# A change to a kernel

A Trainium2 kernel in raw Bass. Each change is traced through the code before it is run; then its result is given, and at the end why.

## The inputs

From the reference program:

~~~python
kernel_name = 'mk_audio_tower_d2_tok_audfeat1024_r4_3ebbc2'
~~~

The reference program's inputs, by name, type and shape:

~~~text
x: float32 [64, 375, 256]
L0_tok_conv_w: float32 [256, 256, 2]
L0_tok_conv_b: float32 [256]
L0_tok_ln_gamma: float32 [256]
L0_tok_ln_beta: float32 [256]
L0_attn_qkv_proj: float32 [768, 256]
L0_attn_qkv_bias: float32 [768]
L0_attn_out_proj: float32 [256, 256]
L0_attn_out_bias: float32 [256]
L0_ffn_w_gate: float32 [704, 256]
L0_ffn_w_up: float32 [704, 256]
L0_ffn_w_down: float32 [256, 704]
L1_attn_omega: float32 [64, 64]
L1_attn_wq: float32 [1024, 256]
L1_attn_wk: float32 [1024, 256]
L1_attn_wv: float32 [1024, 256]
L1_attn_wo: float32 [256, 1024]
L1_attn_bo: float32 [256]
L1_ffn_ln_gamma: float32 [256]
L1_ffn_ln_beta: float32 [256]
L1_ffn_fc1_q: int32 [256, 1024]
L1_ffn_fc1_scales: float32 [2, 1024]
L1_ffn_fc1_bias: float32 [1024]
L1_ffn_fc2_q: int32 [1024, 256]
L1_ffn_fc2_scales: float32 [8, 256]
L1_ffn_fc2_bias: float32 [256]
~~~

## The kernel

This version passes the check below. Parts that the changes do not touch are left out, as marked.

~~~python
import numpy as np
from contextlib import ExitStack
import concourse.bass as bass
from concourse import mybir
fp32 = mybir.dt.float32
fp32r = mybir.dt.float32r
int32 = mybir.dt.int32
ALU = mybir.AluOpType
ACT = mybir.ActivationFunctionType
AX = mybir.AxisListType
BATCH, SEQ, DM = 64, 375, 256
TOK = (SEQ + 1) // 2
EPS = 1e-5
KC = DM // 128
# ... lines 15 to 47 left out
def wait_for(eng, sem, count, last, per=1):
# ... lines 49 to 53 left out
class Steps:
    def __init__(self, eng, sem, tile, per):
        self.eng, self.sem, self.base, self.n, self.per = eng, sem, tile * per, 0, per
    def add(self, instruction):
        instruction.then_inc(self.sem, 1)
        self.n += 1
    def wait(self):
        self.eng.wait_ge(self.sem, self.base + self.n)
# ... lines 62 to 69 left out
def fp4_amax(dve, st, x, small, rows, width):
    st.add(dve.tensor_reduce(small[:rows, 0, :width // BLOCK], blocks(x), AX.X, ALU.max, apply_absolute_value=True))
def fp4_inverse(dve, st, small, rows, width, gain=1.0):
    amax, scale, inv = (small[:rows, k, :width // BLOCK] for k in range(3))
    st.wait()
    st.add(dve.tensor_scalar(scale, amax, 1.0 / (6.0 * gain), 1e-12, ALU.mult, ALU.max))
    st.wait()
    st.add(dve.tensor_scalar(inv, scale, gain * NUDGE, None, ALU.mult))
    st.wait()
    st.add(dve.reciprocal(inv, inv))
# ... lines 80 to 86 left out
def fp4_round2(dve, st, v, m, out):
    st.add(dve.scalar_tensor_tensor(v, m, MAGIC, v, ALU.max, ALU.subtract))
    st.wait()
    st.add(dve.scalar_tensor_tensor(out, m, MAGIC, v, ALU.max, ALU.subtract))
# ... lines 91 to 94 left out
        ident = ctx.enter_context(nc.sbuf_tensor("ident", [128, 128], fp32))
        eps = ctx.enter_context(nc.sbuf_tensor("eps", [128, 4], fp32))
        exponent = ctx.enter_context(nc.sbuf_tensor("exponent", [128, 4], fp32))
        w1_memory = ctx.enter_context(ExitStack())
        w1 = {n: w1_memory.enter_context(nc.sbuf_tensor(n, s, fp32, side="right")) for n, s in (
            ("wq_sb", [128, KC, INNER]), ("wk_sb", [128, KC, INNER]), ("wv_sb", [128, KC, INNER]),
            ("wo_sb", [128, CH, DM]))}
        w1_loaded = ctx.enter_context(nc.semaphore("w1_loaded"))
        layer0(nc, x, conv_w, conv_b, tok_g, tok_b, qkv_w, q_b, k_b, v_b, out_w, out_b, gate_w, up_w, down_w,
               h2_dram, ident, eps, exponent, w1, w1_loaded, wq, wk, wv, wo)
        layer1(nc, omega, bo, ln_g, ln_b, fc1_q, fc1_s, fc1_b, fc2_q, fc2_s, fc2_b, h2_dram, out, ident,
               eps, exponent, w1, w1_memory, w1_loaded)
def row_bc(ap, rows):
    return ap.rearrange("(a n) -> a n", a=1).broadcast_to([rows, ap.shape[0]])
def layer0(nc, x, conv_w, conv_b, tok_g, tok_b, qkv_w, q_b, k_b, v_b, out_w, out_b, gate_w, up_w, down_w,
           h2_dram, ident, eps, exponent, w1, w1_loaded, wq, wk, wv, wo):
    with ExitStack() as ctx:
        def sb(name, shape, dt=fp32):
            return ctx.enter_context(nc.sbuf_tensor(name, shape, dt))
        def sem(name):
            return ctx.enter_context(nc.semaphore(name))
        conv_sb = sb("conv_sb", [128, 2 * KC, DM])
        q_sb, k_sb, v_sb = (sb(n, [128, KC, DM]) for n in ("q_sb", "k_sb", "v_sb"))
        outw_sb = sb("outw_sb", [128, KC, DM])
        gate_w0, up_w0 = (tuple(sb(f"{n}_{p}", [128, KC, F0], fp32r) for p in ("hi", "lo")) for n in ("gate", "up"))
        down_w0 = tuple(sb(f"down_{p}", [128, len(F0C), DM], fp32r) for p in ("hi", "lo"))
# ... lines 121 to 127 stand in the diff
        y0 = sb("y0", [128, DM])
        h0 = sb("h0", [128, DM])
        h0b = [sb(f"h0b{i}", [128, DM]) for i in range(2)]
# ... lines 131 to 137 stand in the diff
        PT = sb("PT_sb", [128, PAIRS, 128])
        rden = sb("rden", [128, H0])
        att = sb("att", [128, H0, D0])
        attT = sb("attT", [128, KC, 128])
        h1 = [sb(f"h1_{i}", [128, DM]) for i in range(2)]
        h1b = [sb(f"h1b{i}", [128, DM]) for i in range(2)]
        ln2 = sb("ln2", [128, DM])
        xq = sb("xq", [128, DM])
        xqT = sb("xqT_hi", [128, KC, 128], fp32r), sb("xqT_lo", [128, KC, 128], fp32r)
        tanh_g = sb("tanh_g", [128, GW])
        hh = sb("hh", [128, F0])
        hq = sb("hq", [128, F0])
        hqT = tuple(sb(f"hqT_{p}", [128, len(F0C), 128], fp32r) for p in ("hi", "lo"))
        h2 = [sb(f"h2_{i}", [128, DM]) for i in range(2)]
        binade = sb("binade", [128, F0])
        small = sb("small", [128, 3, 128])
        binade_x, small_x = sb("binade_x", [128, DM]), sb("small_x", [128, 3, DM // BLOCK])
        stats, moments, rstd = sb("stats", [128, 3, 6]), sb("moments", [128, 3, 2]), sb("rstd", [128, 3, 1])
        nbias = sb("nbias", [128, 3, 1])
        psum = [ctx.enter_context(nc.psum_tensor(f"bank{i}", [128, 512], fp32)) for i in range(2)]
        tp, cv = psum
        sc = ctx.enter_context(nc.psum_tensor("sc", [128, 2, 512], fp32))
        pt = ctx.enter_context(nc.psum_tensor("pt", [128, 2, 512], fp32))
        gu = ctx.enter_context(nc.psum_tensor("gu", [128, 2, 512], fp32))
        wconv, wsmall, wqkv, wout = sem("wconv"), sem("wsmall"), sem("wqkv"), sem("wout")
        wconst, vones, wfold, vbias = sem("wconst"), sem("vones"), sem("wfold"), sem("vbias")
        wconv_hi, wconv_lo = sem("wconv_hi"), sem("wconv_lo")
        wpad, wtrans, whigh, wlow, wdown = sem("wpad"), sem("wtrans"), sem("whigh"), sem("wlow"), sem("wdown")
        W = {n: {k: sem(f"{n}_{k}") for k in ("loaded", "scales", "scaled", "abs", "round", "ready")}
             for n in ("gate", "up", "down")}
        wraw = {"gate": sb("graw", [128, GROUPS, DM]), "up": sb("uraw", [128, GROUPS, DM]), "down": sb("draw", [128, KC, F0])}
        wflat = {n: t[:].rearrange("p j k -> p (j k)") for n, t in wraw.items()}
        width = {"gate": GROUPS * DM, "up": GROUPS * DM, "down": KC * F0}
        wsmall_t = {n: sb(f"{n}_small", [128, 3, width[n] // BLOCK]) for n in wraw}
        wmag = {n: sb(f"{n}_mag", [128, width[n]]) for n in wraw}
        LAST = F0 - 128 * (GROUPS - 1)
        S = {n: sem(n) for n in (
            "stats_seen", "scores_seen", "rs0", "rs1", "rs2", "x_loaded0", "x_loaded1", "x_high", "x_low", "conv_done", "y_step", "ln0", "gb_step", "st1",
            "ln1_ready", "ln1_transposed", "ln1T_copied", "qk_done", "v_done", "qk_copied", "vblk_ready",
            "scores_done", "shift_step", "probs_ready", "p_transposed", "PT_copied", "pv_done", "att_step",
# ... lines 178 to 184 stand in the diff
            return not isinstance(t, int) or 0 <= t - lag < TILES
        def wait(eng, name, count, per=1):
            wait_for(eng, S[name], count, TILES, per)
        def wait_step(eng, name, tile, per, k):
            if isinstance(tile, int) and not 0 <= tile < TILES:
                wait(eng, name, tile + 1, per)
            else:
                eng.wait_ge(S[name], tile * per + k)
        def bank_free(eng, t, prior, others):
            for name, tile, per, k in prior + (others if isinstance(t, int) else []):
                wait_step(eng, name, tile, per, k)
        def wait_stored(eng, name, t, par):
            if not isinstance(t, int) or t >= 0:
                eng.wait_ge(S[f"{name}{par}"], t * 16 + (32 - 16 * par))
        def slots(eng, slot, weights):
            first = 6
            last = first + (TILES - first) // 2 * 2 - 4
            for t in range(first):
                weights(t)
                slot(t, t % 2)
            with nc.Fori(first, last, 2, engines=(eng.engine,), hint_back_edge=True) as t:
                slot(t, 0)
                slot(t + 1, 1)
            for t in range(last, TILES + 4):
                slot(t, t % 2)
        with nc.Block() as block:
# ... lines 211 to 250 left out
                    wait_stored(sp, "h2_stored", TILES - 2 + (TILES + par) % 2, par)
            @block.tensor
            def _(pe):
                def transposes(dst, srcs, done):
                    for o, s in srcs:
                        w = s.shape[1]
                        last = pe.transpose(dst[0:w, o:o + 128], s, ident[:])
                    last.then_inc(S[done], 1)
                def v_product(t):
                    bank_free(pe, t, [("hh_step", t - 4, HH, HH)], [("vblk_ready", t - 2, 4, 4)])
                    wait(pe, "ln1T_copied", t)
                    for n in range(2):
                        for e in range(2):
                            for c in range(KC):
                                last = pe.matmul(gu[64 * e:64 * e + 64, 1, 128 * n:128 * (n + 1)],
                                                 ln1T[:, c, 64 * n:64 * n + 64], v_sb[:, c, 128 * e:128 * (e + 1)],
                                                 start=c == 0, stop=c == KC - 1)
                    last.then_inc(S["v_done"], 1)
                def conv(t, par):
                    bank_free(pe, t, [("h2_ready", t - 5, 1, 1)], [("h1_step", t - 3, H1S, 1), ("y_step", t - 1, YS, 1)])
                    wait(pe, "x_low", t + 1)
                    for c in range(2 * KC):
                        last = product3(pe, cv[:, 0:DM], [x[:, c, :] for x in xTs], [w[:, c, :] for w in conv_w0],
                                        c == 0, c == 2 * KC - 1)
                    last.then_inc(S["conv_done"], 1)
                def xq_transpose(t):
                    bank_free(pe, t, [("ln1T_copied", t - 1, 1, 1)],
                              [("attT_copied", t - 3, 1, 1), ("xqT_split", t - 4, 1, 1)])
                    wait(pe, "xq_ready", t - 2)
# ... lines 280 to 295 stand in the diff
                        last = product3(pe, gu[:, b, 0:GW], [x[:, c, :] for x in xqT],
                                        [x[:, c, r * GW:(r + 1) * GW] for x in w], c == 0, c == KC - 1)
                    last.then_inc(S[done], 1)
                def gate(t, r):
                    if isinstance(t, int) and t == 3 and r == 0:
                        pe.wait_ge(wlow, 8)
                    if r == 0:
                        bank_free(pe, t, [("qk_copied", t - 1, QK, QK)], [("hh_step", t - 4, HH, 3)])
                        wait(pe, "xqT_split", t - 2)
                    else:
                        wait_step(pe, "hh_step", t - 3, HH, 1)
                    half_product(0, gate_w0, r, "gate_done")
                def up(t, r):
                    if r == 0:
                        bank_free(pe, t, [("vblk_ready", t - 1, 4, 4)], [("hh_step", t - 4, HH, HH)])
                    else:
                        wait_step(pe, "hh_step", t - 3, HH, 2)
                    half_product(1, up_w0, r, "up_done")
                def att_transpose(t):
                    bank_free(pe, t, [("xqT_split", t - 3, 1, 1)],
                              [("ln1T_copied", t - 1, 1, 1), ("attT_copied", t - 3, 1, 1)])
                    wait(pe, "att_step", t - 1, ATT)
                    av = att[:].rearrange("p h d -> p (h d)")
                    transposes(tp, [(128 * c, av[:, 128 * c:128 * (c + 1)]) for c in range(KC)], "att_transposed")
                def hq_transpose(t):
                    if isinstance(t, int) and t == 4:
                        pe.wait_ge(wlow, 8 + 6)
                    bank_free(pe, t, [("PT_copied", t - 2, 1, 1)], [("hqT_split", t - 5, 2, 2)])
# ... lines 324 to 327 left out
                def outproj(t):
                    bank_free(pe, t, [("y_step", t, YS, 1)], [("h2_ready", t - 5, 1, 1), ("h1_step", t - 3, H1S, 1)])
# ... lines 330 to 333 left out
                def down(t):
                    bank_free(pe, t, [("h1_step", t - 2, H1S, 1)], [("y_step", t, YS, 1), ("h2_ready", t - 5, 1, 1)])
# ... lines 336 to 345 left out
                def p_transpose(t):
                    if isinstance(t, int) and t == 2:
                        pe.wait_ge(wlow, 8)
                    bank_free(pe, t, [("hqT_split", t - 4, 2, 2)], [("PT_copied", t - 2, 1, 1)])
                    wait(pe, "probs_ready", t)
# ... lines 351 to 353 left out
                    last.then_inc(S["p_transposed"], 1)
                def qk_product(t):
                    if isinstance(t, int) and t == 0:
                        value_bias()
                        pe.wait_ge(wqkv, 16 * 3)
                    bank_free(pe, t, [("hh_step", t - 3, HH, 3)], [("qk_copied", t - 1, QK, QK)])
                    wait(pe, "ln1T_copied", t + 1)
                    for w, o in ((q_sb, 0), (k_sb, 256)):
                        for m in range(KC):
                            for c in range(KC):
                                last = pe.matmul(gu[:, 0, o + 128 * m:o + 128 * (m + 1)], w[:, c, 128 * m:128 * (m + 1)],
                                                 ln1T[:, c, :], start=c == 0, stop=c == KC - 1)
                    last.then_inc(S["qk_done"], 1)
                def pv_product(t, par):
                    wait(pe, "PT_copied", t)
                    wait(pe, "vblk_ready", t, 4)
                    for r in range(2):
                        for c in range(KC):
                            for m in range(2):
                                i = 4 * c + 2 * r + m
                                for n in range(2):
                                    last = pe.matmul(sc[64 * n:64 * n + 64, 0, VW * i:VW * (i + 1)],
                                                     PT[:, 4 * r + 2 * c + m, 64 * n:64 * n + 64], vblk[par][:, i, n, :],
                                                     start=True, stop=True)
                    last.then_inc(S["pv_done"], 1)
                def slot(t, par):
                    if exists(t, 0):
                        conv(t, par)
                    if exists(t, 1):
                        v_product(t)
                    if exists(t, 3):
                        xq_transpose(t)
                    if exists(t, 1):
                        scores(t)
                    if isinstance(t, int) and t == 2:
                        weight_jobs("gate")
                    if isinstance(t, int) and t == 4:
                        down_jobs()
                    if exists(t, 3):
                        gate(t, 0)
                    if exists(t, 2):
                        att_transpose(t)
                    if exists(t, 4):
                        hq_transpose(t)
                    if exists(t, 3):
                        up(t, 0)
                    if exists(t, 2):
                        outproj(t)
                    if isinstance(t, int) and t == 2:
                        weight_jobs("up")
                    if exists(t, 3):
                        gate(t, 1)
                        up(t, 1)
                    if exists(t, 4):
                        down(t)
                    if exists(t, 0):
                        ln1_transpose(t)
                    if exists(t, 1):
                        p_transpose(t)
                    if exists(t, 0):
                        qk_product(t)
                    if exists(t, 1):
                        pv_product(t, 1 - par)
# ... lines 417 to 427 left out
                def value_bias():
                    pe.wait_ge(wfold, 4 + KC)
                    pe.wait_ge(wout, 32)
                    for c in range(KC):
                        last = pe.matmul(sc[:, 0, 0:DM], vb_wide[:, c, :], outw_sb[:, c, :], start=c == 0, stop=c == KC - 1)
                    last.then_inc(vbias, 1)
                def weight_jobs(n):
                    i = ("gate", "up").index(n)
                    pe.wait_ge(W[n]["ready"], 1)
                    pe.wait_ge(S["PT_copied"], 1)
                    for k in range(2 * KC):
                        if 4 * i + k >= 2:
                            pe.wait_ge(wlow, 4 * i + k - 1)
                        weight_rows(n, k // 2, k % 2)
                def down_jobs():
                    pe.wait_ge(W["down"]["ready"], 1)
                    pe.wait_ge(S["PT_copied"], 3)
                    for k in range(2 * KC):
                        c, h = k // 2, k % 2
                        if k >= 2:
                            pe.wait_ge(wlow, 8 + (2 * c - 1 if h == 0 else 3 * c))
                        for f, (b, w) in list(enumerate(F0C))[3 * h:3 * h + 3]:
                            last = pe.transpose(pt[0:w, h, 128 * (f - 3 * h):128 * (f - 3 * h + 1)],
                                                wraw["down"][:, c, b:b + w], ident[:])
                        last.then_inc(wtrans, 1)
                slots(pe, slot, weights)
            @block.scalar
            def _(act):
                def copy(dst, src, done):
                    act.activation(dst, src, ACT.Copy).then_inc(S[done], 1)
                def magnitude(dst, src, done):
                    act.activation(dst, src, ACT.Abs, scale=SLOPE).then_inc(S[done], 1)
                def q_copy(t):
                    for m in range(KC):
                        act.activation(qT[:, m, :], gu[:, 0, 128 * m:128 * (m + 1)], ACT.Identity,
                                       bias=qb_col[:, m:m + 1]).then_inc(S["qk_copied"], 1)
                def k_copy(t):
                    wait(act, "qk_done", t + 1)
# ... lines 466 to 472 stand in the diff
                    wait_step(act, "h1_step", t - 3, H1S, 1)
                    wait(act, "h2_ready", t - 4)
                    copy(h1b[par][:], h1[par][:], "h1b_ready")
                def v_copy(t, par):
                    wait(act, "v_done", t)
                    wait(act, "pv_done", t - 2)
                    for e in range(2):
                        p = slice(64 * e, 64 * e + 64)
                        for n in range(2):
                            c = e * (D0 + 1)
                            copy(vblk[par][p, :, n, c:c + D0],
                                 gu[p, 1, 128 * n:128 * (n + 1)].rearrange("p (i d) -> p i d", d=D0), "vblk_ready")
                def tanh(z, r):
                    wait_step(act, "gate_done", z, 2, r + 1)
                    if r == 0:
                        wait_step(act, "hh_step", z - 1, HH, 3)
                    else:
                        wait_step(act, "hh_step", z, HH, 1)
                    act.activation(tanh_g[:], gu[:, 0, 0:GW], ACT.Tanh, scale=0.5).then_inc(S["tanh_done"], 1)
                def att_copy(t):
                    wait(act, "att_transposed", t - 1)
                    wait(act, "outproj_done", t - 2)
                    copy(attT[:], tp[:, 0:256], "attT_copied")
                def exponentials(t):
                    wait(act, "shift_step", t, SHIFT)
                    act.activation(P[:], P[:], ACT.Exp, scale=SCALE0).then_inc(S["probs_ready"], 1)
# ... lines 499 to 510 left out
                def probs_copy(t):
                    wait(act, "p_transposed", t)
                    wait(act, "pv_done", t - 1)
                    copy(PT[:].rearrange("p i t -> p (i t)"), pt[:].rearrange("p a b -> p (a b)"), "PT_copied")
# ... lines 515 to 570 left out
                        weight_high("up")
                    if exists(t, 0):
                        ln1_normalize(t)
                    if exists(t, 2):
                        ln2_normalize(t, par)
                    if exists(t, 0):
                        ln1_copy(t)
                    if exists(t, 1):
                        probs_copy(t)
                    if exists(t, 3):
                        hq_magnitude(t)
                    if exists(t, 2):
                        xq_magnitude(t)
                    if exists(t, 0):
                        k_copy(t)
                        q_copy(t)
                    if isinstance(t, int) and t == 0:
                        weight_magnitude("up")
                    if isinstance(t, int) and t == 2:
                        weight_magnitude("down")
                def weight_magnitude(n):
                    act.wait_ge(W[n]["scaled"], 1)
                    act.activation(wmag[n][:], wflat[n], ACT.Abs, scale=SLOPE).then_inc(W[n]["abs"], 1)
                def weights(t):
                    if t == 0:
                        x_copy(0, 0)
# ... lines 597 to 603 stand in the diff
                    i = ("gate", "up").index(n)
                    for k in range(2 * KC):
                        c, h = k // 2, k % 2
                        act.wait_ge(wtrans, 4 * i + k + 1)
                        w = split(h)
                        copy_weight((gate_w0, up_w0)[i][0][:, c, w], pt[:, h, 0:w.stop - w.start])
                def down_copy():
                    for c in range(KC):
                        k = slice(128 * c, 128 * (c + 1))
                        for h in range(2):
                            act.wait_ge(wtrans, 8 + 2 * c + h + 1)
                            o = pt[:, h, 0:384].rearrange("p (f k) -> p f k", k=128)
                            n = 3 - h
                            act.activation(down_w0[0][:, 3 * h:3 * h + n, k], o[:, 0:n, :], ACT.Copy).then_inc(wdown, 1)
                        act.activation(down_w0[0][0:LAST, 5, k], o[0:LAST, 2, :], ACT.Copy).then_inc(wdown, 1)
                def copy_weight(dst, src):
                    act.activation(dst, src, ACT.Copy).then_inc(whigh, 1)
                slots(act, slot, weights)
            @block.vector
            def _(dve):
                def row_statistics(st, k, src):
                    st.wait()
                    st.add(dve.bn_stats(stats[:, k, :], src))
                def row_moments(st, k):
                    st.wait_alone(S["stats_seen"])
                    st.add(dve.bn_aggr(moments[:, k, :], stats[:, k, :]))
# ... lines 630 to 636 left out
                def conv_read(t):
                    wait(dve, "conv_done", t + 1)
                    wait(dve, "ln0", t)
                    st = Steps(dve, S["y_step"], t, YS)
                    st.add(dve.tensor_tensor(y0[:], cv[:, 0:DM], convb_bc[:], ALU.add))
                    return st
                def score_blocks():
                    return sc[:].rearrange("p c (h k) -> p (c h) k", k=64)
                def score_max(y):
                    wait(dve, "scores_done", y + 1)
                    st = Steps(dve, S["shift_step"], y, SHIFT)
                    st.add(dve.tensor_reduce(rowmax[:], score_blocks(), AX.X, ALU.max))
                    return st
                def score_shift(y, st):
                    wait(dve, "p_transposed", y)
                    st.wait()
                    st.add(dve.tensor_tensor(P[:], score_blocks(), rowmax[:].unsqueeze(2).broadcast_to([128, H0, 64]),
                                             ALU.subtract))
                    st.end()
                def glu_gate(z, r):
# ... lines 657 to 659 left out
                    dve.scalar_tensor_tensor(hh[:, r * GW:(r + 1) * GW], tanh_g[:], 1.0, gu[:, 0, 0:GW], ALU.add, ALU.mult)\
                        .then_inc(S["hh_step"], 1)
                def glu_up(z, r):
                    g = hh[:, r * GW:(r + 1) * GW]
                    wait_step(dve, "up_done", z, 2, r + 1)
                    dve.wait_ge(S["hh_step"], z * HH + (2 * r + 1))
                    dve.tensor_tensor(g, g, gu[:, 1, 0:GW], ALU.mult).then_inc(S["hh_step"], 1)
                def hq_scales(z):
                    wait(dve, "hq_ready", z)
                    wait(dve, "hh_step", z + 1, HH)
# ... lines 670 to 672 left out
                def h1_add(y, par):
# ... lines 674 to 676 left out
                    st = Steps(dve, S["h1_step"], y, H1S)
                    st.add(dve.tensor_tensor(h1[par][:], cv[:, 0:DM], h0b[par][:], ALU.add))
                    return st
                def h2_add(w, par):
# ... lines 681 to 683 left out
                    dve.tensor_tensor(h2[par][:], cv[:, 0:DM], h1b[par][:], ALU.add).then_inc(S["h2_ready"], 1)
# ... lines 685 to 692 left out
                def xq_scaled(st):
                    st.wait()
                    st.add(fp4_scaled(dve, ln2[:], ln2[:], small_x, 2, 128, DM))
# ... lines 696 to 700 left out
                def att_divide(y):
                    wait(dve, "pv_done", y + 1)
                    wait(dve, "att_transposed", y)
                    st = Steps(dve, S["att_step"], y, ATT)
                    o = sc[:, 0, 0:PAIRS * VW].rearrange("p (h d) -> p h d", d=D0 + 1)
                    st.add(dve.reciprocal(rden[:], o[:, :, D0]))
                    st.wait()
                    st.add(dve.tensor_tensor(att[:], o[:, :, 0:D0], rden[:].unsqueeze(2).broadcast_to([128, H0, D0]),
# ... lines 709 to 721 left out
                def ln0_statistics(t):
                    n_st = Steps(dve, S["st1"], t, ST1)
                    wait_step(dve, "gb_step", t, 3, 2)
                    n_st.add(dve.bn_stats(stats[:, 1, :], h0[:]))
                    return n_st
                def slot(t, par):
# ... lines 728 to 752 left out
                    if isinstance(t, int) and t == 0:
                        dve.wait_ge(wout, 32)
                        dve.wait_ge(vbias, 1)
                        dve.tensor_tensor(outb_bc[:], outb_bc[:], sc[:, 0, 0:DM], ALU.add).then_inc(wfold, 1)
# ... lines 757 to 790 left out
                    fp4_scales(dve, st, wflat[n], wsmall_t[n], 128, width[n])
                    st.end()
                def weight_round(n):
                    dve.wait_ge(W[n]["abs"], 1)
                    st = Steps(dve, W[n]["round"], 0, ROUND2_OPS)
                    fp4_round2(dve, st, wflat[n], wmag[n][:], wflat[n])
                    st.end()
                def weights(t):
                    if t == 0:
                        for n in ("gate", "up"):
                            dve.memset(wraw[n][LAST:128, GROUPS - 1, :], 0.0).then_inc(wpad, 1)
                        dve.wait_ge(wconst, 6)
                        for v in vblk:
                            for e in range(2):
                                for n in range(2):
                                    c = e * (D0 + 1) + D0
                                    dve.memset(v[64 * e:64 * e + 64, :, n, c:c + 1], 1.0).then_inc(vones, 1)
                        dve.wait_ge(wconst, 9)
                        dve.wait_ge(wconv, 16)
                        for kk in range(2):
                            for c in range(KC):
                                w = conv_sb[:, kk * KC + c, c * 128:(c + 1) * 128]
                                dve.scalar_tensor_tensor(w, ident[:], 0.5, w, ALU.mult, ALU.add).then_inc(wfold, 1)
                        dve.wait_ge(wfold, 4)
                        dve.wait_ge(wconv_hi, 1)
                        dve.tensor_tensor(conv_w0[1][:], conv_sb[:], conv_w0[0][:].bitcast(fp32), ALU.subtract)\
                            .then_inc(wconv_lo, 1)
# ... lines 818 to 825 stand in the diff
                        weight_scales("gate", 2)
                def weight_low(n):
                    i = ("gate", "up").index(n)
                    for k in range(2 * KC):
                        c, h = k // 2, k % 2
                        dve.wait_ge(whigh, 4 * i + k + 1)
                        w = split(h)
                        hi, lo = (x[:, c, w] for x in (gate_w0, up_w0)[i])
                        dve.tensor_tensor(lo, pt[:, h, 0:w.stop - w.start], hi.bitcast(fp32), ALU.subtract).then_inc(wlow, 1)
                def split(h):
                    return slice(384 * h, min(F0, 384 * (h + 1)))
                def down_low():
                    for c in range(KC):
                        k = slice(128 * c, 128 * (c + 1))
                        for h, p, g, count in ((0, 128, slice(0, 3), 1), (1, 128, slice(3, 5), 3), (1, LAST, slice(5, 6), 3)):
                            dve.wait_ge(wdown, 3 * c + count)
                            hi, lo = (x[0:p, g, k] for x in down_w0)
                            o = pt[0:p, h, 0:384].rearrange("p (f k) -> p f k", k=128)[:, g.start - 3 * h:g.stop - 3 * h, :]
                            dve.tensor_tensor(lo, o, hi.bitcast(fp32), ALU.subtract).then_inc(wlow, 1)
                slots(dve, slot, weights)
            @block.gpsimd
            def _(pool):
                def rsqrt(t, k):
                    name = f"rs{k}"
                    pool.tensor_tensor(rstd[:, k, :], moments[:, k, 1:2], eps[:, 0:1], ALU.add).then_inc(S[name], 1)
                    pool.tensor_scalar(nbias[:, k, :], moments[:, k, 0:1], -1.0, None, ALU.mult).then_inc(S[name], 1)
# ... lines 852 to 859 left out
                def slot(t, par):
# ... lines 861 to 863 left out
                    if exists(t, 1):
                        pool.wait_ge(S["gb_step"], 3 * (t - 1) + 2)
                        wait_step(pool, "h1_step", t - 3, H1S, 1)
                        pool.tensor_tensor(h0b[1 - par][:], h0[:], outb_bc[:], ALU.add).then_inc(S["gb_step"], 1)
                    if exists(t, 0):
                        wait(pool, "y_step", t + 1, YS)
# ... lines 870 to 873 left out
                        pool.tensor_tensor(h0[:], h0[:], tokb_bc[:], ALU.add).then_inc(S["gb_step"], 1)
                    if exists(t, -1):
                        x_low(t + 1, 1 - par)
                    if exists(t, 0):
                        wait(pool, "st1", t + 1, ST1)
# ... lines 879 to 885 left out
                    if exists(t, 2):
                        wait(pool, "h1_step", t - 1, H1S)
# ... lines 888 to 891 left out
                    if exists(t, 2):
                        wait(pool, "xq_step", t - 1, XQ)
                        fp4_scaled(pool, xq[:], xq[:], small_x, 1, 128, DM).then_inc(S["xq_ready"], 1)
                def weight_scaled(n):
                    pool.wait_ge(W[n]["scales"], SCALE_OPS)
                    fp4_scaled(pool, wflat[n], wflat[n], wsmall_t[n], 2, 128, width[n]).then_inc(W[n]["scaled"], 1)
                def weight_values(n):
                    pool.wait_ge(W[n]["round"], ROUND2_OPS)
                    fp4_scaled(pool, wflat[n], wflat[n], wsmall_t[n], 1, 128, width[n]).then_inc(W[n]["ready"], 1)
                def weights(t):
                    if t == 0:
                        pool.memset(ident[:], 0.0).then_inc(wconst, 1)
                        pool.memset(eighths[:], 1.0).then_inc(wconst, 1)
                        pool.memset(exponent[:], -0.5).then_inc(wconst, 1)
                        pool.memset(eps[:], EPS).then_inc(wconst, 1)
                        for v in vblk:
                            pool.memset(v[:], 0.0).then_inc(wconst, 1)
                        pool.wait_ge(wconst, 6)
                        pool.affine_select(out=ident[:], in_=ident[:], compare_op=ALU.not_equal, fill=1.0, base=0,
                                           pattern=[[-1, 128]], channel_multiplier=1).then_inc(wconst, 1)
                        pool.affine_select(out=eighths[:], in_=eighths[:], compare_op=ALU.is_ge, fill=0.0, base=0,
                                           pattern=[[-D0, 8]], channel_multiplier=1).then_inc(wconst, 1)
                        pool.wait_ge(wconst, 8)
                        pool.affine_select(out=eighths[:], in_=eighths[:], compare_op=ALU.is_ge, fill=0.0,
                                           base=D0 - 1, pattern=[[D0, 8]], channel_multiplier=-1).then_inc(wconst, 1)
                        x_low(0, 0)
# ... lines 918 to 924 stand in the diff
def product3(pe, out, lhs, rhs, start, stop):
    pe.matmul(out, lhs[0], rhs[1], start=start, stop=False)
    pe.matmul(out, lhs[1], rhs[0], start=False, stop=False)
    return pe.matmul(out, lhs[0], rhs[0], start=False, stop=stop)
def layer1(nc, omega, bo, ln_g, ln_b, fc1_q, fc1_s, fc1_b, fc2_q, fc2_s, fc2_b, h2_dram, out, ident, eps, exponent,
           w1, w1_memory, w1_loaded):
    GCH = SLOTS * CH
    with ExitStack() as ctx:
        def sb(name, shape, dt=fp32):
            return ctx.enter_context(nc.sbuf_tensor(name, shape, dt))
        def split(name, shape):
            return sb(name + "_hi", shape, fp32r), sb(name + "_lo", shape, fp32r)
        def sem(name):
            return ctx.enter_context(nc.semaphore(name))
        wq, wk, wv = (split(n, [128, KC, INNER]) for n in ("wq", "wk", "wv"))
        wo = split("wo", [128, CH, DM])
        fc1_w = sb("fc1_w", [128, KC, F1], fp32r)
        fc2 = split("fc2", [128, FC, DM])
        om, norm2 = split("omega2", [128, 128]), sb("norm2", [128, 128], fp32r)
        mask = sb("mask", [128, ST])
        bo_bc, lng_bc, lnb_bc, fc2b_bc = (sb(n, [128, DM]) for n in ("bo_bc", "lng_bc", "lnb_bc", "fc2b_bc"))
        fc1b, fc1s = sb("fc1b", [128, FC]), sb("fc1s", [128, KC * FC])
        A, B, SC = (ctx.enter_context(nc.psum_tensor(n, [128, 2, 512], fp32)) for n in ("bA", "bB", "bS"))
        O, TR = (ctx.enter_context(nc.psum_tensor(n, [128, 512], fp32)) for n in ("bO", "bT"))
        A_flat = A[:].rearrange("p i n -> p (i n)")
        V, hx, xn = sb("V", [128, QT, H1 * VH]), sb("hx", [128, QT, DM]), sb("xn", [128, QT, DM])
# ... lines 951 to 955 left out
        S = {n: sem(n) for n in (
            "stats_seen", "scores_seen", "h2_loaded", "stat3", "rs3", "xn_ready", "h3_start", "xn_transposed", "xT_hi", "xT_lo",
            "v_done", "v_copied_dve", "v_copied_act", "qk_done", "qk_hi", "qk_lo", "sq_hi", "sq_lo", "proj_done",
            "phi_ready", "s_done", "aT_ready", "av_done", "att1_step", "att1_transposed", "attT_hi", "attT_lo",
            "wo_done", "h3_added", "stat4", "rs4", "x4_ready", "res_step", "stat5", "rs5", "h5_ready", "h5_gb",
            "hT_transposed", "hT_hi", "hT_lo", "fc1_done", "pre_step0", "pre_step1", "tanh_done", "y_ready", "y_hi",
# ... lines 962 to 969 left out
        def rsqrt(pool, s, k, name):
            pool.tensor_tensor(rstd[:, k, :], moments[:, k, :, 1], eps[:, 0:QT], ALU.add).then_inc(S[name], 1)
            pool.wait_ge(S[name], 2 * s + 1)
            pool.tensor_tensor(rstd[:, k, :], rstd[:, k, :], exponent[:, 0:QT], ALU.pow).then_inc(S[name], 1)
        def statistics(dve, s, k, src, name):
            st = Steps(dve, S[name], s, 2 * QT)
            for q in range(QT):
                st.add(dve.bn_stats(stats[:, k, q, :], src[:, q, :]))
            st.wait_alone(S["stats_seen"])
            for q in range(QT):
                st.add(dve.bn_aggr(moments[:, k, q, :], stats[:, k, q, :]))
# ... lines 981 to 985 left out
        with ExitStack() as tmp:
            omega2 = tmp.enter_context(nc.sbuf_tensor("omega2", [128, 128], fp32))
            half = tmp.enter_context(nc.sbuf_tensor("half", [128, 128], fp32))
            with nc.Block() as block:
                @block.sync
                def _(sp):
# ... lines 992 to 997 left out
                    for h in range(2):
                        p = slice(64 * h, 64 * h + 64)
# ... lines 1000 to 1038 left out
                def _(dve):
# ... lines 1040 to 1047 left out
                    for h in range(2):
                        p = slice(64 * h, 64 * h + 64)
# ... lines 1050 to 1084 left out
        def wait(eng, name, slot_count, per=1):
            wait_for(eng, S[name], slot_count, SLOTS, per)
        def wait_g(eng, name, chunk_count, per=1):
# ... lines 1088 to 1120 left out
        with nc.Block() as block:
# ... lines 1122 to 1145 left out
            def _(pe):
# ... lines 1147 to 1170 left out
                def c3_scores(g, b):
# ... lines 1172 to 1175 left out
                    for i in range(2):
                        q = slice(QC * i, QC * (i + 1))
                        for o in range(0, HEAD, 64):
                            k = slice(HEADS[i] + o, HEADS[i] + o + 64)
                            for h in range(2):
                                p = slice(64 * h, 64 * h + 64)
                                pe.matmul(SC[o:o + 64, h, q], phi[b][p, 1, k], phi[b][p, 0, q], start=True, stop=True)
                    for i in range(2):
                        tail = slice(TAILS[i], TAILS[i] + TAIL)
                        for h in range(2):
                            p = slice(64 * h, 64 * h + 64)
# ... lines 1187 to 1189 left out
                def c4_av(g, b, sg, c):
# ... lines 1191 to 1194 left out
                    for h in range(2):
                        v = slice((2 * c + h) * VH, (2 * c + h + 1) * VH)
                        def dst(q):
                            return slice((2 * q + h) * VH, (2 * q + h + 1) * VH)
# ... lines 1199 to 1202 left out
                        for i in range(2):
                            p = slice(64 * i, 64 * i + 64)
                            pe.matmul(O[p, dst(2)], aT[b][:, h, TAILS[i]:TAILS[i] + TAIL], V[:, i, v],
                                      start=True, stop=False)
                        for i in range(2):
                            p = slice(64 * i, 64 * i + 64)
                            tails = slice(2 * QC + TAIL * i, 2 * QC + TAIL * (i + 1))
# ... lines 1210 to 1378 left out
            def _(dve):
# ... lines 1380 to 1390 left out
                def ec4(g):
# ... lines 1392 to 1394 left out
                    st.add(dve.tensor_scalar(den[:], o[:, :, :, D1], 1e-6, None, ALU.add))
                    st.wait()
                    st.add(dve.reciprocal(den[:], den[:]))
                    st.wait()
                    st.add(dve.tensor_tensor(att[:], o[:, :, :, 0:D1],
# ... lines 1400 to 1418 left out
                def add_rows(s, j, dst, ready, added):
                    if j > 0:
                        dve.wait_ge(S[added], s * 8 + 2 * j)
                    for i, q in enumerate((slice(0, 2), slice(2, 3))):
                        dve.wait_ge(S[ready], s * 8 + (2 * j + (i + 1)))
                        d = dst[:, q, :].rearrange("p q d -> p (q d)")
                        dve.tensor_tensor(d, A_flat[:, DM * q.start:DM * q.stop], d, ALU.add).then_inc(S[added], 1)
# ... lines 1426 to 1433 left out
                def fc1(s, f):
                    dve.wait_ge(S["fc1_done"], s * (2 * FC) + (2 * f + 2))
                    dve.wait_ge(S[f"pre_step{f % 2}"], s * 8 + (2 * (f // 2) + 1))
                    dve.scalar_tensor_tensor(pre[f % 2][:], A[:, 1, 0:NT], fc1s[:, FC + f:FC + f + 1], pre[f % 2][:],
                                             ALU.mult, ALU.add).then_inc(S[f"pre_step{f % 2}"], 1)
                def fc1_y(s, f):
                    dve.wait_ge(S["tanh_done"], s * FC + (f + 1))
                    y = tanh_y[f % 2][:]
                    dve.scalar_tensor_tensor(y, y, 1.0, pre[f % 2][:], ALU.add, ALU.mult).then_inc(S["y_ready"], 1)
                def fc_weights(k):
                    if k == 0:
                        dve.wait_ge(q1_loaded, 16)
                        dve.tensor_scalar(fc1_w[:], q1[:], -128.0, None, ALU.add).then_inc(fc_step, 1)
# ... lines 1447 to 1449 left out
                    if k == 2:
                        dve.wait_ge(q2_loaded, 16)
                        dve.wait_ge(fc_step, 2)
                        dve.scalar_tensor_tensor(w2[:], q2[:], -128.0, w2[:], ALU.add, ALU.mult).then_inc(fc_step, 1)
# ... lines 1454 to 1498 left out
            def _(pool):
# ... lines 1500 to 1505 left out
                def slot_work(s, c, par):
                    if c == 0 and has_slot(s - 2):
# ... lines 1508 to 1510 left out
                        pool.tensor_tensor(x4[:], x4[:], bc(lnb_bc), ALU.add).then_inc(S["h5_gb"], 1)
                    if c == 1 and has_slot(s):
# ... lines 1513 to 1515 left out
                        pool.tensor_tensor(h3[par][:], hx[:], bc(bo_bc), ALU.add).then_inc(S["h3_start"], 1)
                    if c == 2 and has_slot(s - 2):
                        r = res[par]
                        pool.wait_ge(S["res_step"], (s - 2) * 2 + 1)
                        pool.tensor_tensor(r[:], r[:], bc(fc2b_bc), ALU.add).then_inc(S["res_step"], 1)
# ... lines 1521 to 1528 left out
                    if c == 7 and has_slot(s - 1):
# ... lines 1530 to 1535 left out
                        pool.tensor_tensor(r[:], h3[1 - par][:], x4[:], ALU.add).then_inc(S["res_step"], 1)
# ... lines 1537 to 1586 left out
~~~

## The check

Each version is built for the chip and then run in the instruction-level simulator with its race detector on. The run must end, and the outputs must be finite and agree with the reference within bounds. A version can fail by a data race, a semaphore race, a deadlock, NaN or inf, wrong values, a read of memory that it has not written, or a refusal by the build. The simulator fills memory that was never written with NaN and refuses most reads of bytes that still belong to an earlier tile.

## Change 1, to the kernel above

~~~diff
--- before.py
+++ after.py
@@ -121,7 +121,7 @@
         convb_bc, tokg_bc, tokb_bc, outb_bc = (sb(n, [128, DM]) for n in ("convb_bc", "tokg_bc", "tokb_bc", "outb_bc"))
         qb_col, kb_col, vb_col = (sb(n, [128, KC]) for n in ("qb_col", "kb_col", "vb_col"))
         vb_wide = sb("vb_wide", [128, KC, 128])
-        eighths, rowmask, kb_masked = sb("eighths", [128, 8]), sb("rowmask", [128, 4]), sb("kb_masked", [128, KC, 4])
+        eighths, fourths, rowmask, kb_masked = sb("eighths", [128, 8]), sb("fourths", [128, 4]), sb("rowmask", [128, 2]), sb("kb_masked", [128, KC, 2])
         conv_w0 = tuple(sb(f"conv_{p}", [128, 2 * KC, DM], fp32r) for p in ("hi", "lo"))
         xT = [sb(f"xT{i}", [128, 2 * KC, 128]) for i in range(2)]
         xTs = sb("xT_hi", [128, 2 * KC, 128], fp32r), sb("xT_lo", [128, 2 * KC, 128], fp32r)
@@ -131,7 +131,7 @@
         ln1 = sb("ln1", [128, DM])
         ln1T = sb("ln1T", [128, KC, 128])
         qT = sb("qT", [128, KC, 128])
-        kblk = sb("kblk", [128, KC, 2, 4, 64])
+        kblk = sb("kblk", [128, KC, 2, 2, 64])
         vblk = [sb(f"vblk{i}", [128, PAIRS, 2, VW]) for i in range(2)]
         rowmax = sb("rowmax", [128, H0])
         P = sb("P", [128, H0, 64])
@@ -178,7 +178,7 @@
             "att_transposed", "attT_copied", "outproj_done", "h1_step", "h1b_ready", "ln2_ready", "xq_step", "xabs_ready", "xq_ready",
             "xq_transposed", "xqT_copied", "xqT_split", "gate_done", "up_done", "tanh_done", "hh_step", "hqa_step", "hv_ready", "habs_ready", "hqb_step",
             "hq_ready", "hq_transposed", "hqT_copied", "hqT_split", "down_done", "h2_ready", "h2_stored0", "h2_stored1")}
-        QK, YS, H1S, ST1, HH, SHIFT, ATT = KC + 4 * KC, 3, 3, 2, 4, 2, 2
+        QK, YS, H1S, ST1, HH, SHIFT, ATT = KC + 2 * KC, 3, 3, 2, 4, 2, 2
         XM = SCALE_OPS + 1
         XQ = XM + ROUND2_OPS
         def exists(t, lag):
@@ -280,16 +280,18 @@
                     transposes(tp, [(128 * c, xq[:, 128 * c:128 * (c + 1)]) for c in range(KC)], "xq_transposed")
                 def scores(t):
                     if isinstance(t, int) and t == 1:
-                        pe.wait_ge(wfold, 6 + 2 * KC)
+                        pe.wait_ge(wfold, 7 + 2 * KC)
                     wait(pe, "qk_copied", t, QK)
                     wait(pe, "att_step", t - 1, ATT)
                     pe.sem_inc(S["scores_seen"], 1)
                     for c in range(KC):
-                        for r in range(2):
-                            for n in range(2):
-                                p = slice(64 * r, 64 * r + 64)
-                                last = pe.matmul(sc[64 * n:64 * n + 64, r, 256 * c:256 * (c + 1)],
-                                                 qT[p, c, 64 * n:64 * n + 64], kblk[p, c, n, :, :], start=True, stop=True)
+                        for m in range(2):
+                            for r in range(2):
+                                for n in range(2):
+                                    p = slice(64 * r + 32 * m, 64 * r + 32 * m + 32)
+                                    o = 256 * c + 128 * m
+                                    last = pe.matmul(sc[64 * n:64 * n + 64, r, o:o + 128], qT[p, c, 64 * n:64 * n + 64],
+                                                     kblk[p, c, n, :, :], start=True, stop=True)
                     last.then_inc(S["scores_done"], 1)
                 def half_product(b, w, r, done):
                     for c in range(KC):
@@ -466,7 +468,7 @@
                     wait(act, "scores_done", t)
                     for c in range(KC):
                         src = gu[:, 0, 256 + 128 * c:256 + 128 * (c + 1)].rearrange("p (n k) -> p n k", n=2)
-                        for j in range(4):
+                        for j in range(2):
                             act.activation(kblk[:, c, :, j, :], src, ACT.Identity, bias=kb_masked[:, c, j:j + 1],
                                            scale=rowmask[:, j:j + 1]).then_inc(S["qk_copied"], 1)
                 def h1_copy(t, par):
@@ -597,7 +599,7 @@
                         act.wait_ge(wfold, 4)
                         act.activation(conv_w0[0][:], conv_sb[:], ACT.Copy).then_inc(wconv_hi, 1)
                         act.wait_ge(wsmall, 16 * 6)
-                        act.wait_ge(wfold, 5 + 2 * KC)
+                        act.wait_ge(wfold, 6 + 2 * KC)
                 def split(h):
                     return slice(384 * h, min(F0, 384 * (h + 1)))
                 def weight_high(n):
@@ -818,8 +820,10 @@
                         dve.wait_ge(wsmall, 16 * 6)
                         for c in range(KC):
                             dve.tensor_copy(vb_wide[:, c, :], vb_col[:, c:c + 1].broadcast_to([128, 128])).then_inc(wfold, 1)
-                        dve.tensor_tensor(rowmask[:], eighths[:, 0:4], eighths[:, 4:8], ALU.add).then_inc(wfold, 1)
+                        dve.tensor_tensor(fourths[:], eighths[:, 0:4], eighths[:, 4:8], ALU.add).then_inc(wfold, 1)
                         dve.wait_ge(wfold, 5 + KC)
+                        dve.tensor_tensor(rowmask[:], fourths[:, 0:2], fourths[:, 2:4], ALU.add).then_inc(wfold, 1)
+                        dve.wait_ge(wfold, 6 + KC)
                         for c in range(KC):
                             dve.tensor_scalar(kb_masked[:, c, :], rowmask[:], kb_col[:, c:c + 1], None, ALU.mult)\
                                 .then_inc(wfold, 1)
@@ -918,7 +922,7 @@
                         pool.wait_ge(wsmall, 16 * 6)
                     if t == 1:
                         weight_values("gate")
-                        pool.wait_ge(wfold, 6 + 2 * KC)
+                        pool.wait_ge(wfold, 7 + 2 * KC)
                     if t == 3:
                         weight_values("down")
                 slots(pool, slot, weights)
~~~

### Trace

1. Hunks in order.
- a. New `fourths` [128,4]; `rowmask` shrinks to [128,2], `kb_masked` to [128,KC,2].
- b. `kblk` shrinks to [128,KC,2,2,64].
- c. `QK` goes from 10 to 6 (KC = 2); semaphore `qk_copied`.
- d. `scores`: the `wfold` wait goes from 10 to 11; 8 matmuls over 64 partitions become 16 over 32 partitions, each writing 128 columns of `sc`, bank r.
- e. `k_copy`: j runs to 2; touches `kblk`, `gu` bank 0, `qk_copied`.
- f. ACT `wfold` wait goes from 9 to 10.
- g. DVE: one more add and one more `wfold` increment; `fourths`, `rowmask`.
- h. POOL `wfold` wait goes from 10 to 11.

2. `wfold` counts. All printed increments are on DVE. Four folds of `conv_sb` give 4. Two `vb_wide` copies give 6. The `fourths` add gives 7. `dve.wait_ge(wfold, 5 + KC)` is 7, so the `rowmask` add reads a completed `fourths`. That add gives 8, and `dve.wait_ge(wfold, 6 + KC)` is 8, before the two `kb_masked` writes, which give 9 and 10. The `outb_bc` add in slot 0 gives 11. ACT needs `kb_masked`: `6 + 2 * KC` = 10. PE in `scores(1)` must not overwrite `sc` before the `outb_bc` add has read it: `7 + 2 * KC` = 11. POOL reads `outb_bc` after 11. `value_bias` waits on `4 + KC` = 6, which still marks `vb_wide`. Each wait on ACT, PE and POOL names the same instruction as before the change.

3. `qk_copied` counts. `k_copy` now increments KC × 2 = 4 times and `q_copy` 2 times, 6 per tile, equal to `QK`. Every printed wait on it (`scores`, `bank_free` in `gate` and `qk_product`) uses the name `QK`. After tile 0 the count is 6, after tile 5 it is 36; `wait_step(..., t - 1, QK, QK)` at t = 6 asks 5 × 6 + 6 = 36. The body of `wait_for` is left out and untouched.

4. Mask values. The two selects on `eighths` keep 1 where p − D0·j ≥ 0 and D0 − 1 − p + D0·j ≥ 0, so column j marks rows of head j in a chunk. `sc` viewed as `(c h) k` with k = 64 gives 16 heads, and DM = 256 gives D0 = 16. `fourths[p,j]` is 1 where (p//16) mod 4 = j; `rowmask[p,j]` is 1 where (p//16) mod 2 = j. `eighths` is read after `dve.wait_ge(wconst, 9)`. `fourths` is fully written before its only read. All operands start at partition 0.

5. Score layout. For (c, m, r) the 32 rows from 64r + 32m hold heads 4r + 2m and 4r + 2m + 1 of chunk c. Block j of `kblk` is zero outside parity j, so output column 256c + 128m + 64j holds head 4r + 2m + j. The earlier code put head 4r + j' at column 256c + 64j'. With j' = 2m + j the column is 256c + 128m + 64j, the same place. First trip: c=0, m=0, r=0 writes bank 0, columns 0..127. Last trip: c=1, m=1, r=1 writes bank 1, columns 384..511. All 512 columns of both banks are covered for both n, and the values equal the old ones.

6. Accumulation flags. Each matmul has `start=True, stop=True` and overwrites its own columns; a later start clears bits only, and nothing in the loop accumulates into these columns. No stale sum can arise.

7. Operand legality. Start partitions of `qT[p, ...]` and `kblk[p, ...]` are 0, 64 (m=0) and 32, 96 (m=1); both operands share p. Outputs start at 0 or 64 with 64 partitions. The Trainium skill, "TensorE: Matmul & The Clock Gate", lists 0/32/64/96 as tile positions taken from the operands' start partitions, and reports a measured four-row-tile packing with K=32. Start 96 with 32 rows is therefore a hardware position. The moving operand is 128 elements. The same page notes that the matmuls of such distinct row groups run concurrently, a few ns apart, and complete in program order.

8. Do two row tiles now write one bank and quadrant? Issue order for c=0:
- 1: rows 0-31, bank 0, partitions 0-63, columns 0..127
- 2: rows 0-31, bank 0, partitions 64-127
- 3: rows 64-95, bank 1, partitions 0-63
- 4: rows 64-95, bank 1, partitions 64-127
- 5: rows 32-63, bank 0, partitions 0-63, columns 128..255
- 6: rows 32-63, bank 0, partitions 64-127
- 7, 8: rows 96-127, bank 1.

Matmuls 1 and 5 come from row tiles 0 and 32 and write bank 0, quadrants 0 and 1. The same holds for 2 and 6, for 3 and 7, and for 4 and 8. In the earlier code r chose both the row tile and the bank, so each bank had a single row tile; m breaks that pairing.

9. Does anything hold matmul 5 until matmul 1 has drained? The waits of `scores` (`wfold`, `qk_copied`, `att_step`) all precede the loop, and the only increment is `last.then_inc(S["scores_done"], 1)`. Matmuls 1 to 8 occupy eight different tiles of the array: four row groups times two column halves. Matmuls 2, 3 and 4 use neither matmul 1's tile nor matmul 5's, so no reuse of a tile forces a gap. Completion in program order does not keep the write streams from overlapping. The Trainium skill, "PSUM — Partial Sum Buffer", states that different row tiles may not access one bank at the same time, that software has to synchronise them, and that two such writes into one bank and quadrant raised the collision error. Disjoint columns do not help, since the guard is by bank and quadrant. At the change of c the pattern repeats in reverse: matmul 9 (rows 0-31, bank 0) follows matmul 5 (rows 32-63, bank 0) with no wait. The conflict is first met in `scores(1)`, the first tile, and on every tile after it.

10. Remaining places. `k_copy` keeps `wait(act, "scores_done", t)` before overwriting `kblk`, and that increment still sits on the last matmul. DVE's `score_max` waits on the same semaphore. SBUF use falls, as `kblk` halves. `pv_product` and the `PT` index are unchanged and match the layout of step 5; its matmuls use all 128 rows.

11. Weighing. Semaphore counts, masks, indices and coverage close in steps 2 to 6, so no deadlock, unwritten read or wrong value is expected from them. A refusal of start partition 96 is possible only through builder behaviour that the printed lines do not show. The unsynchronised writes of two row tiles into one bank of `sc` are in the instruction stream on every schedule. The forecast is a PSUM bank conflict reported as a race in the first `scores` call.

Verdict before the run: it fails with a data race (chance of passing: 33 in 100).

### Result

The version failed with a data race.

~~~text
PsumBankConflict: PSUM bank conflict (core 0): PE WRITE(sc) and the earlier PE WRITE(sc) both use PSUM bank 2, partitions 0-31, and nothing orders them: the earlier instruction is PE instruction #45 and engine PE is only synchronized with PE instructions through #24. PSUM collision: two Tensor Engine matmuls from different row tiles (stationary operands at SBUF partitions 0 and 32, tiling mode 32x64) write the same PSUM bank quadrant (partitions 0-63 and 0-63) without ordering. The PE array runs different row tiles of one tiling mode concurrently; on trn2 this is NRT error 1004 (PSUM_COLLISION) at 4 or more fp32 columns per matmul and silently wrong sums at 1-2 columns.
Prior Instruction I-247 :  PE Matmult out=[dt.float32@sc_set:[[1024, 64], [1, 128]]] in=[dt.float32@kblk_set:[[512, 32], [1, 128]], dt.float32@qT_set:[[256, 32], [1, 64]]] start_tensor_calc=True stop_tensor_calc=True tile_size=(32, 64) tile_position=(0, 0) 
Current Instruction I-251 :  PE Matmult out=[dt.float32@sc_set+128:[[1024, 64], [1, 128]]] in=[dt.float32@kblk_set+16384:[[512, 32], [1, 128]], dt.float32@qT_set+8192:[[256, 32], [1, 64]]] start_tensor_calc=True stop_tensor_calc=True tile_size=(32, 64) tile_position=(32, 0) 
~~~

## Trying a fix

Steps 8 and 9 found it. The earlier write, I-247 at tile_position (0, 0), is matmul 1; the current I-251 at (32, 0), sc+128, is matmul 5; PE is synchronized only through #24, before #45. A repair must order every row-tile change within a bank. With m outermost, one completion wait suffices.

~~~diff
--- before.py
+++ after.py
@@ -175,5 +175,5 @@
             "stats_seen", "scores_seen", "rs0", "rs1", "rs2", "x_loaded0", "x_loaded1", "x_high", "x_low", "conv_done", "y_step", "ln0", "gb_step", "st1",
             "ln1_ready", "ln1_transposed", "ln1T_copied", "qk_done", "v_done", "qk_copied", "vblk_ready",
-            "scores_done", "shift_step", "probs_ready", "p_transposed", "PT_copied", "pv_done", "att_step",
+            "scores_half", "scores_done", "shift_step", "probs_ready", "p_transposed", "PT_copied", "pv_done", "att_step",
             "att_transposed", "attT_copied", "outproj_done", "h1_step", "h1b_ready", "ln2_ready", "xq_step", "xabs_ready", "xq_ready",
             "xq_transposed", "xqT_copied", "xqT_split", "gate_done", "up_done", "tanh_done", "hh_step", "hqa_step", "hv_ready", "habs_ready", "hqb_step",
@@ -285,6 +285,6 @@
                     wait(pe, "att_step", t - 1, ATT)
                     pe.sem_inc(S["scores_seen"], 1)
-                    for c in range(KC):
-                        for m in range(2):
+                    for m in range(2):
+                        for c in range(KC):
                             for r in range(2):
                                 for n in range(2):
@@ -293,4 +293,7 @@
                                     last = pe.matmul(sc[64 * n:64 * n + 64, r, o:o + 128], qT[p, c, 64 * n:64 * n + 64],
                                                      kblk[p, c, n, :, :], start=True, stop=True)
+                        if m == 0:
+                            last.then_inc(S["scores_half"], 1)
+                            wait(pe, "scores_half", t)
                     last.then_inc(S["scores_done"], 1)
                 def half_product(b, w, r, done):
~~~

Each m half uses one row tile per bank, and the second half starts after the eighth matmul completes, which in program order covers the first seven. scores(t) is tile t - 1, so the count is t; later increments follow this wait on PE. The att_step wait orders successive tiles. scores_done keeps one increment. Risks are one more semaphore, the left-out body of wait_for, and a second fault hidden behind this early conflict; all look small. Chance of passing: 85 in 100.

The patched version passed the check.

The pass bears out one wait between the m halves and the count t. The chip was not involved, since the patched version was not run on one. It cures the fault: the 32-row tiles and the halved `kblk` stay. Given up is the overlap of m=0 matmuls with m=1 matmuls, including pairs in different banks. The printed parts of `pv_product` and `c3_scores` need no such wait. The forecast named its reliance on the left-out body of `wait_for`.

## Why change 1 failed

The deciding rule comes from the Trainium skill, "PSUM — Partial Sum Buffer": different row tiles must not write one bank at once, and software must order them. Before the change r chose both the row tile and the bank of `sc`, so the loop needed no wait. With 128 columns per matmul, a chip would raise error 1004 (not run).

The trace in hindsight. The forecast was right, by the real cause. Steps 8 and 9 decided it. One phrase of step 9 is false: "the only increment is `last.then_inc(S["scores_done"], 1)`". `scores` has two increments, the other being `pe.sem_inc(S["scores_seen"], 1)` before the loop, which cannot order two matmuls inside the loop against each other. The `wfold` values 7, 8, 10, 11 and `QK` = 6 recount correctly. Step 3 rested on the left-out body of `wait_for`, and step 4 inferred D0 = 16 from a view of `sc`. The doubt of step 11 is settled: start partition 96 was not refused by the build, and the patched version keeps it.

To carry over. When a change splits a matmul's contraction into narrower partition slices, list the row tile and the PSUM bank and quadrant of each matmul. Two row tiles of one tiling mode that write one bank and quadrant must be ordered by a completion wait, direct or through another engine, or by an explicit drain, even on disjoint columns; otherwise, for example, give each its own bank.
